# A change to a kernel

A Trainium2 kernel in raw Bass. Each change is traced through the code before it is run; then its result is given, and at the end why.

## The inputs

The reference program's inputs, by name, type and shape:

~~~text
x: float32 [4, 512, 512]
ctx_2048: float32 [4, 512, 512]
mask_BxS2_bk0: bool [4, 512]
L0_attn_q_w: float32 [512, 512]
L0_attn_q_b: float32 [512]
L0_attn_kv_w: float32 [1024, 512]
L0_attn_kv_b: float32 [1024]
L0_attn_o_w: float32 [512, 512]
L0_xattn_gamma: float32 []
L0_ffn_w_gate: float32 [2048, 512]
L0_ffn_w_up: float32 [2048, 512]
L0_ffn_w_down: float32 [512, 2048]
L1_attn_Wqkv: float32 [512, 1536]
L1_attn_bqkv: float32 [1536]
L1_attn_Wo: float32 [512, 512]
L1_attn_bo: float32 [512]
L1_ffn_gate_up_packed: int32 [2816, 64]
L1_ffn_gate_up_scales: float16 [4, 2816]
L1_ffn_down_packed: int32 [512, 176]
L1_ffn_down_scales: float16 [11, 512]
~~~

## The kernel

This version passes the check below. Parts that the changes do not touch are left out, as marked.

~~~python
from contextlib import ExitStack
import concourse.bass as bass
import numpy as np
from concourse import mybir
F32 = mybir.dt.float32
F32R = mybir.dt.float32r
BF16 = mybir.dt.bfloat16
F16 = mybir.dt.float16
I32 = mybir.dt.int32
U32 = mybir.dt.uint32
U8 = mybir.dt.uint8
U16 = mybir.dt.uint16
# ... lines 13 to 15 left out
P = 128
B, S, D = 4, 512, 512
NT = S // P
NF = D // P
LOWEST = -3.0e38
LN_EPS = 1e-5
ROUND = 1.5 * 2.0 ** 23
# ... lines 23 to 25 left out
        self.nc, self.tiles, self.names, self.stage, self.sems = nc, tiles, names, stage, []
    def sbuf(self, name, shape, dt=F32, side="left"):
        return self.tiles.enter_context(self.nc.sbuf_tensor(f"{self.stage}_{name}", shape, dt, side=side))
    def sem(self, name):
        self.sems.append(self.names.enter_context(self.nc.semaphore(f"{self.stage}_{name}")))
        return self.sems[-1]
# ... lines 32 to 38 left out
        for sem in self.sems:
# ... lines 40 to 47 left out
def transpose_tiles(pe, bank, source, ident, tiles=4):
    for k in range(tiles):
        last = pe.transpose(bank[:, k * P:(k + 1) * P], source[:, k, :], ident)
    return last
def split_matmuls(pe, bank, lhs, rhs, tiles, before=None):
# ... lines 53 to 56 left out
        last = pe.matmul(bank, lhs(a, k), rhs(c, k), start=n == 0, stop=n == len(steps) - 1)
# ... lines 58 to 60 left out
    for sem, value in waits:
# ... lines 62 to 64 left out
def wait_tile(eng, sem, b, t, per=1, k=None):
# ... lines 66 to 77 left out
        self.X, self.stats, self.mean_var = X, tiles.stats, tiles.mean_var
# ... lines 79 to 91 left out
    def scale(self, dve, b, tiles=range(NT)):
# ... lines 93 to 101 left out
        self.X, self.stats, self.mean_var = X, tiles.stats, tiles.mean_var
# ... lines 103 to 138 left out
        act.activation(self.tile(b, t), self.tile(b, t), ACT.Identity, bias=self.var[:, i:i + 1],
                       scale=self.rstd[:, i:i + 1]).then_inc(self.normed, 1)
# ... lines 141 to 149 left out
def rope_attention(nc, block, names, pairs, x_in, xT_in, qk_wT, v_w, o_wT, qk_bias, qk_bias_turned, v_bias, cos, sin, X, norm_tiles, banks, ident):
    NQ = 2 * NF
    with ExitStack() as ctx:
        m = Memory(nc, ctx, names, "rope")
        wT = m.sbuf("wT", [P, 2, NF, 2, D], F32R)
        xt = m.sbuf("xt", [P, NF, S])
        fold = m.sbuf("fold", [P, 2, NF, D], F32R)
        bias = m.sbuf("bias", [P, NQ])
        bias_turned = m.sbuf("bias_turned", [P, NQ])
        v_column = m.sbuf("v_column", [P, NF])
# ... lines 160 to 169 left out
        neg = m.sbuf("neg", [P, NT])
        total = m.sbuf("total", [P, NT])
        inverse = m.sbuf("inverse", [P, NT])
# ... lines 173 to 188 left out
        consts, v_loaded, o_loaded = (m.sem(n) for n in ("consts", "v_loaded", "o_loaded"))
# ... lines 190 to 198 left out
        v_ready, v_biased, v_high, v_low = (m.sem(n) for n in ("v_ready", "v_biased", "v_high", "v_low"))
        scores_ready, neg_ready, probs_ready, p_turned, p_high, p_low = (
            m.sem(n) for n in ("scores_ready", "neg_ready", "probs_ready", "p_turned", "p_high", "p_low"))
        out_ready, inverted = m.sem("out_ready"), m.sem("inverted")
# ... lines 203 to 244 left out
        def _(pool):
            def add(b, o):
# ... lines 247 to 468 left out
class TernaryWeights:
# ... lines 470 to 476 left out
        self.first = m.sbuf("first", [P, self.CHUNK], BF16, side="right")
        self.sums = m.sbuf("sums", [P, 3, 8], side="right")
# ... lines 479 to 483 left out
        self.ones_set, self.summed, self.totals, self.spread, self.measured, self.rated, self.clipped, self.kept = (
            m.sem(n) for n in ("ones_set", "summed", "totals", "spread", "measured", "rated", "clipped", "kept"))
# ... lines 486 to 492 left out
        columns = rows(sources[w])[:, :, c * D:(c + 1) * D] if w < 2 else rows(sources[w])[:, 4 * c:4 * c + 4]
# ... lines 494 to 501 left out
    def total(self, dve, of, n):
# ... lines 503 to 517 left out
    def shift_by_act(self, act, n):
        act.wait_ge(self.rated, n // 8 + 1)
        act.activation(self.chunks[n], self.chunks[n], ACT.Copy, scale=self.rate[:, n // 4:n // 4 + 1],
                       bias=ROUND).then_inc(self.shifted_by_act, 1)
# ... lines 522 to 535 left out
class HeadPairs:
# ... lines 537 to 539 left out
        self.ctx_in, self.X = ctx_in, X
# ... lines 541 to 568 left out
    def lows(self, pool, g):
# ... lines 570 to 576 left out
def head_attention(nc, block, names, past, pairs, start, ctxT_in, gamma_in, w_ternary, weights, X, norm_tiles, banks, ident):
    DH, NH = 64, 2
# ... lines 579 to 582 left out
    BY_ACT = (1, 3, 4, 6, 7)
# ... lines 584 to 589 left out
    with ExitStack() as ctx:
# ... lines 591 to 596 left out
        neg = m.sbuf("neg", [P, 2, TILES])
        total = m.sbuf("total", [P, 2, TILES])
        inverse = m.sbuf("inverse", [P, 2, TILES])
        spread = m.sbuf("spread", [P, 2, D])
# ... lines 601 to 607 left out
        scores_ready, neg_ready, probs_ready, p_turned, kept_by_act, kept_by_dve = (
            m.sem(n) for n in ("scores_ready", "neg_ready", "probs_ready", "p_turned", "kept_by_act", "kept_by_dve"))
        inverted, o_ready, spread_ready, spread_kept, scaled = (
            m.sem(n) for n in ("inverted", "o_ready", "spread_ready", "spread_kept", "scaled"))
# ... lines 612 to 646 left out
        def _(pool):
# ... lines 648 to 650 left out
            def add(g):
# ... lines 652 to 752 left out
        def _(pe):
            for n in range(ALL + TILES):
# ... lines 755 to 765 left out
                if g == MEANS and k == 3:
# ... lines 767 to 769 left out
                    pe.matmul(banks[7][:, 0:2], weights.ones[:], weights.sums2[:, 0:2], start=True,
                              stop=True).then_inc(weights.spread, 1)
                t = n - LAG
                if 0 <= t < ALL:
# ... lines 774 to 778 left out
                    transpose_tiles(pe, banks[3 + t % 2], probs[:, t % 4].rearrange("p (l q) -> p l q", l=NF),
                                    ident).then_inc(p_turned, 1)
                if g >= 1 and k in (4, 6):
# ... lines 782 to 794 left out
                    if f0 == 2:
                        last.then_inc(o_ready, 1)
                        pe.wait_ge(gamma_ready, 1)
                        pe.wait_ge(inverted, j + 1)
                        if j >= 1:
                            pe.wait_ge(spread_kept, j)
                        if g == MEANS:
                            pe.wait_ge(weights.measured, 1)
                        for qq in range(NF):
                            for hh in range(NH):
                                at = slice(DH * hh, DH * hh + DH)
                                one = inverse[:, j % 2, hh * NF + qq:hh * NF + qq + 1].to_broadcast([P, DH])
                                last = pe.matmul(banks[7][at, qq * P:(qq + 1) * P], one, gamma_eye[:], start=True, stop=True)
                        last.then_inc(spread_ready, 1)
            start.turn_q(pe, 0)
        return Past(norm, names, m.sems)
class TernaryStart:
# ... lines 812 to 818 left out
        self.weights, self.hadamard, self.X, self.banks, self.ident = weights, hadamard, X, banks, ident
# ... lines 820 to 835 left out
    def quantized(self, dve, t):
        i = slice(t % NT, t % NT + 1)
        x = self.X[:, t // NT, t % NT, :]
        if t == 0:
            dve.tensor_copy(self.eye16[:], self.ident).then_inc(self.eye_ready, 1)
# ... lines 841 to 844 left out
        dve.reciprocal(self.rate[:, i], self.step_x[:, i]).then_inc(self.rated, 1)
        dve.tensor_scalar(self.steps[:, t % NT], self.weights.mean[:, 0:2], self.step_x[:, i], None, ALU.mult)
        dve.wait_ge(self.rated, t + 1)
        dve.tensor_scalar(self.q32[:], x, self.rate[:, i], ROUND, ALU.mult, ALU.add).then_inc(self.q_shifted, 1)
# ... lines 849 to 853 left out
    def turn_q(self, pe, t, bank=None):
# ... lines 855 to 860 left out
    def keep_q(self, act, t, bank=None):
        act.wait_ge(self.q_turned, t + 1)
        source = (self.banks[5][:] if bank is None else bank).bitcast(BF16)
        act.activation(self.qT[:, t % 2].rearrange("p f n -> p (f n)"), source[:, 0:D], ACT.Copy).then_inc(self.qT_ready, 1)
class CausalStart:
    DH, GH = 32, 4
# ... lines 867 to 871 left out
    def __init__(self, nc, names, begin, top, gpsimd_copies, wqkv, qk_bias, X, banks, ident):
        m = self.m = Memory(nc, None, names, "causal_start")
        self.nc, self.begin, self.end, self.top, self.bottom = nc, begin, begin, top, top
        self.wqkv, self.qk_bias, self.X, self.banks, self.ident = wqkv, qk_bias, X, banks, ident
        GH = self.GH
        self.wH, self.wL = self.right("wH", [P, NF, 3 * D]), self.right("wL", [P, NF, 3 * D])
        self.raw = nc.alloc_sbuf_tensor_at("causal_raw", [P, NF, 3 * D], F32, offset=self.bottom)
        self.xT = self.right("xT", [P, 2, NF, S])
        self.qk = self.left("qk", [P, 2, 2, S], F32R)
# ... lines 881 to 890 stand in the diff
        self.bias_loaded, self.warmed, self.masks, self.scaled_bias = (
            m.sem(n) for n in ("bias_loaded", "warmed", "masks", "scaled_bias"))
# ... lines 893 to 895 left out
    def left(self, name, shape, dt=F32):
        size = -(-int(np.prod(shape[1:])) * 4 // 32) * 32
        self.end += size
        return self.nc.alloc_sbuf_tensor_at(f"causal_{name}", shape, dt, offset=self.end - size)
# ... lines 900 to 911 left out
    def load_bias(self, sp):
        sp.dma_start(self.bias[:], self.qk_bias).then_inc(self.bias_loaded, 16)
# ... lines 914 to 933 left out
    def warm(self, act):
        act.wait_ge(self.bias_loaded, 16)
        act.activation(self.extra[:, 0:1], self.bias[:, 0:1], ACT.Exp).then_inc(self.warmed, 1)
    def scale_bias(self, dve):
        dve.wait_ge(self.warmed, 1)
        dve.tensor_scalar(self.bias[:, 0:NF], self.bias[:, 0:NF], self.SCALE, None, ALU.mult).then_inc(self.scaled_bias, 1)
    def turn_x(self, pe, f):
        transpose_tiles(pe, self.banks[f], self.X[:, 0][:, :, f * P:(f + 1) * P], self.ident).then_inc(self.x_turned, 1)
    def x_highs(self, act, f):
        act.wait_ge(self.x_turned, f + 1)
        act.activation(self.xT[:, 0, f], self.banks[f][:], ACT.Copy).then_inc(self.x_high, 1)
# ... lines 945 to 950 left out
        w, at = (self.wH, self.wL), slice(j * D, j * D + P)
# ... lines 952 to 954 left out
    def high(self, act, G, j, bank):
# ... lines 956 to 958 left out
        if G:
            for copies in self.stacked[j]:
                act.wait_ge(copies, 16 * 3 * self.GH // 2 * G)
        act.activation(self.qk[:, j, 0], bank[:], ACT.Identity, bias=self.column(G, j)).then_inc(self.qk_high, 1)
    def low(self, dve, G, j, bank):
        dve.wait_ge(self.qk_high, 2 * G + j + 1)
        dve.scalar_tensor_tensor(out=self.qk[:, j, 1], in0=bank[:], scalar=self.column(G, j),
                                 in1=self.qk[:, j, 0].bitcast(F32), op0=ALU.add, op1=ALU.subtract).then_inc(self.qk_low, 1)
    def stack(self, eng, G, j, by):
        DH, to = self.DH, (self.qS, self.kS)[j]
        eng.wait_ge(self.qk_low, 2 * G + j + 1)
        for c, part in enumerate(self.PARTS[j]):
            for h in (2 * by, 2 * by + 1):
                eng.dma_start(to[DH * c:DH * c + DH, G % 2, h].bitcast(F32),
                              self.qk[DH * h:DH * h + DH, j, part].bitcast(F32)).then_inc(self.stacked[j][by], 16)
    def masked_above(self, pool):
        ones = self.qk[:, 1, 1].bitcast(F32)[:, 0:P]
        pool.memset(self.lowest[:], self.MASKED).then_inc(self.masks, 1)
# ... lines 977 to 981 left out
        pool.tensor_copy(self.mask[:], ones).then_inc(self.masks, 1)
def ternary_ffn(nc, block, names, past, start, then, w_ternary, weights, X, norm_tiles, banks, ident):
# ... lines 984 to 990 left out
    with ExitStack() as ctx:
# ... lines 992 to 1328 left out
        def _(pe):
# ... lines 1330 to 1392 left out
            def step(t):
                gate_up(t, 0)
                if t == 2:
                    pe.wait_ge(weights.totals, 2)
                    pe.matmul(banks[4][:, 0:1], weights.ones[:], weights.sums2[:, 2:3], start=True,
                              stop=True).then_inc(weights.spread, 1)
# ... lines 1399 to 1428 left out
            then.project(pe, 1)
            down(LAST - 1)
# ... lines 1431 to 1437 stand in the diff
    MASKED = first.MASKED
    TILE = (3, 3, 3, 3, 2, 2, 2, 2, 1, 1, 0)
    FIRST = (0, 1, 2, 3, 0, 1, 2, 3, 0, 2, 0)
    HEADS = (1, 1, 1, 1, 1, 1, 1, 1, 2, 2, 4)
    UNITS = ((3, 0), (3, 1), (3, 2), (3, 3), (2, 0), (2, 1), (2, 2), (1, 0), (1, 1), (0, 0))
    NU = len(UNITS) + 1
    ROW = (0, 4, 7, 9)
    TURN = (5, 6, 7, 8, 9, 10, 11, 12, 13, 14, 15)
    BY_ACT = (1, 3, 4, 5, 7, 8, 9)
# ... lines 1447 to 1451 left out
    SUMS = 3
    TURN_X = ((5, 7), (6, 6), (8, 6), (9, 7))
    COPIES = 16 * 3 * GH // 2
    LATER = (NT - 1) * GH
    with ExitStack() as ctx:
# ... lines 1457 to 1472 stand in the diff
        flat = pT[:].rearrange("p r h t -> p (r h t)")
        bo = spread[:]
        at_tile = (None, 7 * GH * P, 4 * GH * P, 0)
        def probs_of(i):
            if i == 0:
                return probs_of(2)[:, :, 0:P]
            return probs[:, at_tile[i]:at_tile[i] + (i + 1) * GH * P].rearrange("p (h s) -> p h s", h=GH)
# ... lines 1480 to 1496 stand in the diff
            b, at = divmod(n - OUT, NF * STEPS)
            t, half = divmod(at, STEPS)
# ... lines 1499 to 1506 left out
        def unit_kept(n):
            G, u = divmod(n, NU)
            first = sum(one in BY_ACT for one in range(u))
            if u in BY_ACT:
                return kept_by_act, G * len(BY_ACT) + first + 1
            return kept_by_dve, G * (NU - len(BY_ACT)) + u - first + 1
# ... lines 1513 to 1518 left out
        def stack(eng, G, j, by):
# ... lines 1520 to 1522 left out
            first.stack(eng, G, j, by)
        @block.sync
        def _(sp):
            stack(sp, 0, 0, 0)
            stack(sp, 0, 1, 0)
# ... lines 1528 to 1534 stand in the diff
                stack(sp, G, 1, 0)
                if G == NF + 5:
                    past.clear(sp, norm.var_ready)
            sp.wait_ge(qk_ready, 2 * GROUPS)
            start.load(sp)
        @block.gpsimd
        def _(pool):
            past.over(pool)
# ... lines 1543 to 1549 stand in the diff
            first.kv_lows(pool, 9)
            stack(pool, 1, 1, 1)
            first.kv_lows(pool, 11)
            for G in range(1, GROUPS + 1):
                b, g = divmod(G, NF)
                if G % NF in (2, 0):
# ... lines 1556 to 1561 left out
                    for t in (0, 1) if G % NF else (2, 3):
                        pool.tensor_tensor(X[:, past_b, t, :], X[:, past_b, t, :], o_bias[:], ALU.add).then_inc(biased, 1)
# ... lines 1564 to 1570 left out
        def _(act):
            past.over(act)
            def x_highs(b, f, bank):
                act.wait_ge(x_turned, b * NF + f + 1)
                act.activation(xT[:, 0, f], banks[bank][:], ACT.Copy).then_inc(x_high, 1)
            def keep(G, u):
                act.wait_ge(p_turned, G * NU + u + 1)
                act.wait_ge(values_done, G)
                i, j = UNITS[u]
                act.activation(pT[:, ROW[j] + i - j].rearrange("p h t -> p (h t)"), banks[3 + (G * NU + u) % 2][:],
                               ACT.Copy).then_inc(kept_by_act, 1)
            def keep_v(b, t):
                act.wait_ge(v_ready, b * NT + t + 1)
                act.wait_ge(values_done, b * NF)
                act.activation(v[:, t], banks[6 + t % 2][:], ACT.Copy).then_inc(v_kept, 1)
            def exps(n):
# ... lines 1587 to 1589 left out
                if i == 0:
                    act.wait_ge(p_turned, G * NU + 5)
                elif G:
                    act.wait_ge(p_turned, (G - 1) * NU + (None, 9, 10, 4)[i])
                for one in range(heads):
                    at = columns.start + one
                    act.activation(probs_of(i)[:, h + one], view[:, one], ACT.Exp, bias=neg[:, G % 2, at:at + 1],
# ... lines 1597 to 1605 stand in the diff
                act.activation(spread[:], banks[7][:], ACT.Copy).then_inc(spread_kept, 1)
            for n in range(GROUPS * STEPS + 10):
                G, k = divmod(n, STEPS)
                b, g = divmod(G, NF)
                for u in BY_ACT:
                    if (k - TURN[u] - 1) % STEPS == 0 and 0 <= (n - TURN[u] - 1) // STEPS < GROUPS:
                        keep((n - TURN[u] - 1) // STEPS, u)
                if G + 1 < GROUPS and k - late(G + 1) in (PROJECT[0][-1] + 1, PROJECT[1][-1] + 1):
                    first.high(act, G + 1, (PROJECT[0][-1] + 1, PROJECT[1][-1] + 1).index(k - late(G + 1)), bank_of(G + 1, (PROJECT[0][-1] + 1, PROJECT[1][-1] + 1).index(k - late(G + 1))))
# ... lines 1615 to 1626 stand in the diff
                if G >= 1 and k == 0:
                    own_weights(G - 1)
        @block.vector
        def _(dve):
# ... lines 1631 to 1635 left out
            def keep(G, u):
                dve.wait_ge(p_turned, G * NU + u + 1)
                dve.wait_ge(values_done, G)
                i, j = UNITS[u]
                dve.tensor_copy(pT[:, ROW[j] + i - j].rearrange("p h t -> p (h t)"),
                                banks[3 + (G * NU + u) % 2][:]).then_inc(kept_by_dve, 1)
            def cover(n):
# ... lines 1643 to 1645 left out
                if heads == 1:
                    dve.copy_predicated(own_tile[:, 0], mask[:], lowest[:, 0:1].to_broadcast([P, P])).then_inc(masked, 1)
                else:
                    dve.copy_predicated(own_tile, mask[:].unsqueeze(1).to_broadcast([P, heads, P]),
                                        lowest[:, 0:1].unsqueeze(1).to_broadcast([P, heads, P])).then_inc(masked, 1)
            def tops(n):
# ... lines 1652 to 1654 left out
                if i == NT - 1:
                    dve.tensor_reduce(neg[:, G % 2, columns], view, AX, ALU.max, negate=True).then_inc(neg_ready, 1)
                else:
                    dve.tensor_reduce(neg[:, G % 2, columns], view, AX, ALU.max, negate=True).then_inc(tops_ready, 1)
                if n + 1 < GROUPS * STEPS:
                    cover(n + 1)
                if i < NT - 1:
                    dve.wait_ge(tops_ready, G * (STEPS - GH) + k - GH + 1)
                    dve.tensor_scalar(neg[:, G % 2, columns], neg[:, G % 2, columns], -MASKED, None,
                                      ALU.min).then_inc(neg_ready, 1)
            def invert(G):
# ... lines 1666 to 1672 stand in the diff
                old = total[:, G % 2]
# ... lines 1674 to 1689 stand in the diff
                if G >= SLOTS:
                    dve.wait_ge(out_ready, ((G - SLOTS) // NF + 1) * NT)
                dve.tensor_tensor(oT[:, G % SLOTS], banks[5][:], spread[:], ALU.mult).then_inc(o_scaled, 1)
# ... lines 1693 to 1699 stand in the diff
                dve.tensor_tensor(X[:, b, t, :], banks[5][:], X[:, b, t, :], ALU.add).then_inc(norm.summed, 1)
            cover(0)
            for n in range(GROUPS * STEPS + 11):
# ... lines 1703 to 1721 left out
                    past.norm.scale(dve, 0, B * NT - 4 + n)
                if n == 7:
# ... lines 1724 to 1735 stand in the diff
                    invert(G - 1)
                if half == 2:
# ... lines 1738 to 1744 left out
            for t in range(NT):
                dve.wait_ge(out_ready, (B - 1) * NT + t + 1)
                dve.tensor_tensor(X[:, B - 1, t, :], banks[6 + t % 2][:], X[:, B - 1, t, :], ALU.add).then_inc(norm.summed, 1)
        @block.tensor
        def _(pe):
            w = (wH, wL)
            def turn_x(b, f, bank):
# ... lines 1752 to 1754 left out
                if bank == 7:
                    pe.wait_ge(spread_kept, b * NF - (3 if f == 0 else 2))
                elif f > 1:
                    pe.wait_ge(x_low, b * NF + f)
                transpose_tiles(pe, banks[bank], X[:, b][:, :, f * P:(f + 1) * P], ident).then_inc(x_turned, 1)
            def project(G, j, n):
                at = slice(j * D + G % NF * P, j * D + (G % NF + 1) * P)
                a, c = PASSES[n]
                if n == 0:
                    if G < NF:
                        first.wait_split(pe, j, G)
                    pe.wait_ge(x_high, (G // NF + 1) * NF)
                    pe.wait_ge(x_low, G // NF * NF + 3)
                    if bank_of(G, j) is banks[7]:
                        pe.wait_ge(spread_kept, max(G - 2, 0))
# ... lines 1770 to 1773 left out
                    if G % NF == 2 and j == 0:
                        pe.wait_ge(v_kept, G // NF * NT + 3)
# ... lines 1776 to 1781 left out
            def project_v(b, t):
                if b == 0:
                    first.wait_split(pe, 2, NF - 1)
                if t % 2:
                    pe.wait_ge(spread_kept, b * NF)
                else:
                    pe.wait_ge(qk_low, 2 * (b * NF + 2))
                if t >= 2:
                    pe.wait_ge(v_kept, b * NT + t - 1)
                split_matmuls(pe, banks[6 + t % 2][:], lambda a, k: xT[:, a, k, t * P:(t + 1) * P],
                              lambda a, k: w[a][:, k, 2 * D:3 * D], NF).then_inc(v_ready, 1)
            def sum_values(b):
                pe.wait_ge(v_kept, (b + 1) * NT)
                if b == 0:
                    pe.wait_ge(bias_kept, 1)
                pe.wait_ge(o_scaled, b * NF)
# ... lines 1798 to 1804 stand in the diff
                view, i, h, heads, _ = tile(n)
                if k == 0:
                    for copies in q_stacked + k_stacked:
                        pe.wait_ge(copies, COPIES * (G + 1))
                if n >= 3:
                    pe.wait_ge(probs_ready, exps_done(n - 3))
                for one in range(heads):
                    last = pe.matmul(view[:, one], qS[0:3 * DH, G % 2, h + one, i * P:(i + 1) * P],
                                     kS[0:3 * DH, G % 2, h + one, 0:(i + 1) * P], start=True, stop=True)
                last.then_inc(scores_ready, 1)
            def turn(G, u):
                n = G * NU + u
                i, j = UNITS[u]
                pe.wait_ge(probs_ready, G * NT * GH + GH * (NT - i))
                if n >= 2:
                    pe.wait_ge(*unit_kept(n - 2))
# ... lines 1821 to 1840 stand in the diff
                    pe.wait_ge(norm.summed, (b - 1) * NT)
                for j in range(NT):
                    for h in range(GH):
                        last = pe.matmul(banks[5][DH * h:DH * h + DH, j * P:], v[:, j, g * P + DH * h:g * P + DH * h + DH],
                                  pT[:, ROW[j]:ROW[j] + NT - j, h], start=j == 0, stop=False, skip_group_check=True)
                last.then_inc(values_done, 1)
# ... lines 1847 to 1856 stand in the diff
                    pe.wait_ge(v_kept, (G // NF + 1) * NT)
# ... lines 1858 to 1866 stand in the diff
                    pe.wait_ge(o_scaled, (b + 1) * NF + (t if b + 1 < B else 0))
                    if b + 1 == B and t >= 2:
                        pe.wait_ge(norm.summed, b * NT + t - 1)
                for k in (2 * half, 2 * half + 1):
                    last = pe.matmul(banks[bank][:], oT[:, (b * NF + k) % SLOTS, t * P:(t + 1) * P], w_o[:, k], start=k == 0, stop=k == NF - 1)
                if half:
# ... lines 1873 to 1879 stand in the diff
            score(0)
            past.over(pe)
# ... lines 1882 to 1898 stand in the diff
                        tail(G - 1)
                    if k == SPREAD:
                        spread_inverse(G - 1)
                if G + 1 < GROUPS:
# ... lines 1903 to 1922 left out
        return Past(norm, names, m.sems + first.m.sems)
GU = 1408
NI = GU // P
class Fp4Weights:
# ... lines 1927 to 1971 left out
    def unpack(self, act, i):
        act.wait_ge(self.packed, i + 1)
        act.activation(self.values[:, :, i], self.bits[:, i % 2].bitcast(F16), ACT.Copy, scale=self.UNPACK).then_inc(self.unpacked, 1)
    def sort(self, act, b, t, X):
        act.activation(self.x_sorted[:, t].rearrange("p (g n j) -> p g n j", g=self.NG, n=4),
                       X[:, b, t, :].rearrange("p (g j n) -> p g n j", g=self.NG, n=4), ACT.Copy).then_inc(self.sorted_x, 1)
class MemoryStart:
    def __init__(self, nc, names, ctx_in, ctxT_in, mask_in, X, banks, ident):
        m = self.m = Memory(nc, None, names, "start")
        self.ctx_in, self.ctxT_in, self.mask_in, self.X, self.banks, self.ident = ctx_in, ctxT_in, mask_in, X, banks, ident
# ... lines 1982 to 1986 left out
        self.mask = self.place("mask", [P, S], U8)
# ... lines 1988 to 2002 left out
    def load_mask(self, sp, b):
        sp.dma_start(self.mask[:], self.mask_in[b].to_broadcast([P, S])).then_inc(self.mask_loaded, 16)
# ... lines 2005 to 2022 left out
def memory_attention(nc, block, names, past, start, weights, then, fp4_in, X, norm_tiles, banks, ident):
# ... lines 2024 to 2032 left out
    with ExitStack() as stack:
        m = Memory(nc, stack, names, "memory")
        start.room(m)
        raw_turned, raw, mask, drop, xT = start.raw_turned, start.raw, start.mask, start.drop, start.xT
# ... lines 2037 to 2044 left out
        neg = m.sbuf("neg", [P, NT])
        warmed = m.sbuf("warmed", [P, 1])
        total = m.sbuf("total", [P, NT])
        inverse = m.sbuf("inverse", [P, NT])
# ... lines 2049 to 2054 left out
        scores_ready, tops_ready, neg_ready, probs_ready, p_turned, p_high, p_low = (
            m.sem(n) for n in ("scores_ready", "tops_ready", "neg_ready", "probs_ready", "p_turned", "p_high", "p_low"))
        inverted, factors, read = (m.sem(n) for n in ("inverted", "factors", "read"))
# ... lines 2058 to 2188 left out
        def _(dve):
# ... lines 2190 to 2220 left out
            def add(s):
# ... lines 2222 to 2258 left out
        def _(pe):
# ... lines 2260 to 2271 left out
            def score(s):
                b = s // NT
                pe.wait_ge(x_low, s + 1)
                pe.wait_ge(key_low, NF * (b + 1))
                if s >= 2:
                    pe.wait_ge(tops_ready, s - 1)
                split_matmuls(pe, banks[2 + s % 2][:], lambda a, k: xT[:, s % 2, a, k], lambda a, k: keys[b % 2][:, a, k],
                              NF).then_inc(scores_ready, 1)
# ... lines 2280 to 2316 left out
        self.weights, self.d_packed, self.d_scales, self.banks, self.ident = weights, d_packed, d_scales, banks, ident
# ... lines 2318 to 2343 left out
def fp4_ffn(nc, block, names, past, start, weights, out, X, norm_tiles, banks, ident):
# ... lines 2345 to 2347 left out
    STEPS = B * NI
# ... lines 2349 to 2351 left out
    with ExitStack() as stack:
# ... lines 2353 to 2362 left out
        inverse = m.sbuf("inverse", [P, NT])
        sums, distances = m.sbuf("sums", [P, NT]), m.sbuf("distances", [P, NT])
# ... lines 2365 to 2459 left out
        def _(act):
# ... lines 2461 to 2466 left out
            def first(n):
# ... lines 2468 to 2534 left out
        def _(dve):
# ... lines 2536 to 2581 left out
            def add(k):
# ... lines 2583 to 2716 left out
def decoder_kernel(nc, ins, out):
    with ExitStack() as ctx:
        X = ctx.enter_context(nc.sbuf_tensor("X", [P, B, NT, D], F32))
        eye = ctx.enter_context(nc.sbuf_tensor("eye", [P, P], F32))
        norm_tiles = [NormTiles(nc, ctx, n) for n in range(2)]
        banks = [ctx.enter_context(nc.psum_tensor(f"bank{n}", [P, 512], F32)) for n in range(8)]
        ident = eye[:]
        eye_ready = ctx.enter_context(nc.semaphore("eye_ready"))
        gpsimd_copies = [ctx.enter_context(nc.semaphore(f"{x}_stacked_by_gpsimd")) for x in "qk"]
        with nc.Block() as block:
# ... lines 2727 to 2743 left out
            with ExitStack() as shared:
# ... lines 2745 to 2754 left out
                causal_start = CausalStart(nc, causal_names, ternary_start.begin, top, gpsimd_copies, i["wqkv"], i["causal_bias"], X, banks, ident)
                ternary = ternary_ffn(nc, block, ternary_names, heads, ternary_start, causal_start, w_ternary, weights, X, norm_tiles[0], banks, ident)
                heads.names.close()
            ternary.sems += weights.m.sems + ternary_start.m.sems
# ... lines 2759 to 2765 stand in the diff
                weights = Fp4Weights(nc, shared, names())
                fp4_in = (i["gu_packed"], i["gu_scales"])
                fp4_names = names()
                fp4_start = Fp4Start(nc, fp4_names, weights, i["d_packed"], i["d_scales"], banks, ident)
                memory = memory_attention(nc, block, memory_names, causal, start, weights, fp4_start, fp4_in, X, norm_tiles[0], banks, ident)
# ... lines 2771 to 2779 left out
def rope_tables():
# ... lines 2781 to 2783 left out
    cos, sin = np.cos(angles).astype(np.float32), np.sin(angles).astype(np.float32)
    return np.concatenate([cos, cos]), np.concatenate([-sin, sin])
def hadamard(n):
    h = np.ones((1, 1), np.float32)
    while h.shape[0] < n:
# ... lines 2789 to 2803 stand in the diff
    gu_order = np.stack([order, order + GU], axis=1).reshape(-1)
    gu_halfwords = ca(a["L1_ffn_gate_up_packed"]).view(np.uint16)[gu_order]
    d_halfwords = ca(a["L1_ffn_down_packed"]).view(np.uint16).T
    d_rows = [np.arange(P), P + np.arange(P)] + [
        np.concatenate([2 * P + np.arange(96), 2 * P + 32 * j + np.arange(32)]) for j in range(3)]
    d_groups = np.stack([r[::32] // 32 for r in d_rows])
    return {
# ... lines 2811 to 2814 left out
        "x": ca(a["x"]), "xT": ca(a["x"].transpose(0, 2, 1)),
        "ctx": ca(a["ctx_2048"]), "ctxT": ca(a["ctx_2048"].transpose(0, 2, 1)),
        "gamma": ca(a["L0_xattn_gamma"]).reshape(1, 1),
        "w_gate": ca(a["L0_ffn_w_gate"].T), "w_up": ca(a["L0_ffn_w_up"].T), "w_down": ca(a["L0_ffn_w_down"].T),
# ... lines 2819 to 2825 stand in the diff
        "v_bias": ca(a["L0_attn_kv_b"][D:].reshape(NF, P).T), "cos": ca(cos), "sin": ca(sin),
    }
def kernel(**inputs):
# ... lines 2829 to 2835 stand in the diff
    decoder_kernel(nc, ins, out)
    result = run_bass_kernel_spmd(nc, [{f"in_{name}": a for name, a in arrays.items()}], core_ids=[0])
    return result.results[0]["out"]
~~~

## The check

Each version is built for the chip and then run in the instruction-level simulator with its race detector on. The run must end, and the outputs must be finite and agree with the reference within bounds. A version can fail by a data race, a semaphore race, a deadlock, NaN or inf, wrong values, a read of memory that it has not written, or a refusal by the build. The simulator fills memory that was never written with NaN and refuses most reads of bytes that still belong to an earlier tile.

## Change 1, to the kernel above

~~~diff
--- before.py
+++ after.py
@@ -881,10 +881,7 @@
         self.bias, self.extra = self.left("bias", [P, 2 * NF]), self.left("extra", [P, NT * GH])
         self.mask, self.lowest = self.left("mask", [P, P], I32), self.left("lowest", [P, 1])
         self.neg, self.total = self.left("neg", [P, 2, NT * GH]), self.left("total", [P, 2, NT * GH])
-        self.weight = self.left("weight", [P, (NT - 1) * NT * GH])
-        self.count, self.inverse = self.left("count", [P, NT * GH]), self.left("inverse", [P, NT * GH])
-        self.v_column, self.weightT = self.left("v_column", [P, NF]), self.left("weightT", [P, (NT - 1) * P])
-        self.step_in = self.left("step_in", [P, NT - 1, (NT - 1) * GH])
+        self.count, self.v_column = self.left("count", [P, NT * GH]), self.left("v_column", [P, NF])
         self.end = begin + TernaryStart.SIZE
         self.qS, self.kS = self.left("qS", [P, 2, GH, S], F32R), self.left("kS", [P, 2, GH, S], F32R)
         self.w_loaded = [m.sem(f"w_loaded_{n}") for n in range(len(self.PIECES))]
@@ -1431,7 +1428,7 @@
             turn_y(LAST)
             down(LAST)
         return Past(norm, names, m.sems)
-def causal_attention(nc, block, names, past, first, start, v_bias, wo, bo_row, later, own_head, X, norm_tiles, banks, ident):
+def causal_attention(nc, block, names, past, first, start, v_bias, wo, bo_row, later, own_head, inverse_head, low_rows, X, norm_tiles, banks, ident):
     DH, GH = first.DH, first.GH
     GROUPS = B * NF
     STEPS = 11
@@ -1457,16 +1454,18 @@
         m = Memory(nc, ctx, names, "causal")
         first.room(m)
         wH, wL, xT, qS, kS = first.wH, first.wL, first.xT, first.qS, first.kS
-        mask, lowest, neg, total, weight = first.mask, first.lowest, first.neg, first.total, first.weight
-        count, extra, inverse, v_column, wT = first.count, first.extra, first.inverse, first.v_column, first.weightT
-        step_in = first.step_in
+        mask, lowest, neg, total = first.mask, first.lowest, first.neg, first.total
+        count, extra, v_column = first.count, first.extra, first.v_column
+        step_in = m.sbuf("step_in", [P, NT - 1, P])
+        own, of_head, lows = m.sbuf("own", [P, P]), m.sbuf("of_head", [P, P], F32R), m.sbuf("lows", [P, 2])
+        cols, cols_top = m.sbuf("cols", [P, P]), m.sbuf("cols_top", [P, P], F32R)
+        colsT = m.sbuf("colsT", [P, P], F32R)
         w_o = m.sbuf("w_o", [P, NF, D])
         o_bias = m.sbuf("o_bias", [P, D])
         v = m.sbuf("v", [P, NT, D])
         probs = m.sbuf("probs", [P, GH * 9 * P])
         pT = m.sbuf("pT", [P, 10, GH, P])
-        tails_own = m.sbuf("tails_own", [64, D])
-        tails, own = tails_own[0:LATER], tails_own[32:32 + LATER]
+        tails = m.sbuf("tails", [P, D], F32R)
         spread = m.sbuf("spread", [P, S])
         oT = m.sbuf("oT", [P, SLOTS, S])
         norm = Norm(m, X, norm_tiles)
@@ -1480,17 +1479,19 @@
         wo_loaded, consts, counts, bias_ready, bias_kept, biased = (
             m.sem(n) for n in ("wo_loaded", "consts", "counts", "bias_ready", "bias_kept", "biased"))
         x_turned, x_high, x_low, qk_ready, qk_low = first.x_turned, first.x_high, first.x_low, first.qk_ready, first.qk_low
-        v_ready, v_kept, sums_ready, tails_kept = (m.sem(n) for n in ("v_ready", "v_kept", "sums_ready", "tails_kept"))
+        v_ready, v_kept, sums_ready, tails_ready, tails_high, tails_kept = (
+            m.sem(n) for n in ("v_ready", "v_kept", "sums_ready", "tails_ready", "tails_high", "tails_kept"))
         (q_stacked, k_stacked) = first.stacked
         scores_ready, masked, tops_ready, neg_ready, probs_ready, p_turned, kept_by_act, kept_by_dve = (
             m.sem(n) for n in ("scores_ready", "masked", "tops_ready", "neg_ready", "probs_ready", "p_turned",
                                "kept_by_act", "kept_by_dve"))
-        weights_ready, counted, wholed, inverted, spread_ready, spread_kept = (
-            m.sem(n) for n in ("weights_ready", "counted", "wholed", "inverted", "spread_ready", "spread_kept"))
+        weights_ready, counted, wholed, inverted, cols_high, spread_ready, spread_kept, table_ready = (
+            m.sem(n) for n in ("weights_ready", "counted", "wholed", "inverted", "cols_high", "spread_ready", "spread_kept",
+                               "table_ready"))
         values_done, o_ready, o_scaled, out_ready = (m.sem(n) for n in ("values_done", "o_ready", "o_scaled", "out_ready"))
         later_tiles = slice(0, LATER)
-        padded = weight[:, 0:(NT - 1) * LATER].rearrange("p (i c) -> p i c", c=LATER)
-        own_columns = weight[:].rearrange("p (i c) -> p i c", c=LATER + GH)[:, :, 0:GH]
+        copies_of = cols[:].rearrange("p (i c h) -> p i c h", i=NT, h=GH)
+        own_columns, inverse_columns = copies_of[:, 0:NT - 1, 0:3], copies_of[:, :, 3:5]
         def by_tile(columns):
             return columns.rearrange("p (i h) -> p i h", h=GH)
         def out_at(n):
@@ -1528,7 +1529,7 @@
             past.over(sp)
             sp.dma_start(w_o[:], rows(wo)).then_inc(wo_loaded, 16)
             for to, source in ((v_column[:], v_bias), (bo, bo_row.to_broadcast([P, D])),
-                               (step_in[:], later[:, :, 0:LATER]), (own, own_head[0:LATER])):
+                               (step_in[:], later), (own[:], own_head), (oT[:, 0, 0:P], inverse_head), (lows[:], low_rows)):
                 sp.dma_start(to, source).then_inc(consts, 16)
             for G in range(1, GROUPS):
                 stack(sp, G, 0, 0)
@@ -1543,7 +1544,7 @@
             past.norm.root(pool, 0, B * NT - 1)
             for i in range(NT):
                 pool.memset(count[:, i * GH:(i + 1) * GH], float(P * (NT - 1 - i))).then_inc(counts, 1)
-            pool.memset(weight[:], 0.0).then_inc(counts, 1)
+            pool.memset(cols[:], 0.0).then_inc(counts, 1)
             for n in (4, 5, 6, 7):
                 first.kv_lows(pool, n)
             stack(pool, 1, 0, 1)
@@ -1597,9 +1598,18 @@
                                    accum_out=total[:, G % 2, at:at + 1]).then_inc(probs_ready, 1)
             def own_weights(G):
                 act.wait_ge(*((counted, G) if G else (counts, NT + 1)))
-                act.activation(own_columns, by_tile(neg[:, G % 2, later_tiles]), ACT.Exp,
-                               bias=lowest[:, 0:1]).then_inc(weights_ready, 1)
+                act.wait_ge(p_turned, G * NU)
+                act.activation(own_columns, by_tile(neg[:, G % 2, later_tiles]).unsqueeze(2).to_broadcast([P, NT - 1, 3, GH]),
+                               ACT.Exp, bias=lowest[:, 0:1]).then_inc(weights_ready, 1)
+            def col_highs(G):
+                act.wait_ge(p_turned, (G + 1) * NU)
+                act.wait_ge(spread_ready, G)
+                act.activation(cols_top[:], banks[3 + ((G + 1) * NU - 1) % 2][:, 0:P], ACT.Copy).then_inc(cols_high, 1)
+            def tail_highs(b):
+                act.wait_ge(tails_ready, b + 1)
+                act.activation(tails[:], spread[:], ACT.Copy).then_inc(tails_high, 1)
             def keep_spread(G):
+                act.wait_ge(tails_kept, G // NF + 1)
                 act.wait_ge(spread_ready, G + 1)
                 if G >= 1:
                     act.wait_ge(o_scaled, G)
@@ -1615,12 +1625,19 @@
                 for f in range(NF):
                     if b + 1 < B and n - b * NF * STEPS == 2 * STEPS + TURN_X[f][0] + 1:
                         x_highs(b + 1, f, TURN_X[f][1])
+                if G >= 1 and k == TURN[NU - 1] + 1 - STEPS:
+                    col_highs(G - 1)
                 if G >= 1 and k == SPREAD + 1:
                     keep_spread(G - 1)
                 if G < GROUPS:
                     exps(n)
+                if g == 1 and k == SUMS + 1 and G < GROUPS:
+                    tail_highs(b)
                 if n < 8:
                     first.w_highs(act, n + 4)
+                if n == 8:
+                    act.wait_ge(consts, 16 * 6)
+                    act.activation(of_head[:], oT[:, 0, 0:P], ACT.Copy).then_inc(table_ready, 1)
                 for t in range(NT):
                     if g == (VALUE[t] + 1) // STEPS and k == (VALUE[t] + 1) % STEPS and G < GROUPS:
                         keep_v(b, t)
@@ -1666,7 +1683,7 @@
                 if G == 0:
                     dve.wait_ge(counts, NT + 1)
                 dve.wait_ge(weights_ready, G + 1)
-                dve.tensor_tensor(by_tile(extra[:, later_tiles]), own_columns, by_tile(count[:, later_tiles]),
+                dve.tensor_tensor(by_tile(extra[:, later_tiles]), own_columns[:, :, 0], by_tile(count[:, later_tiles]),
                                   ALU.mult).then_inc(counted, 1)
                 dve.wait_ge(counted, G + 1)
                 dve.wait_ge(probs_ready, (G + 1) * NT * GH)
@@ -1674,16 +1691,15 @@
                 dve.tensor_tensor(old[:, later_tiles], old[:, later_tiles], extra[:, later_tiles],
                                   ALU.add).then_inc(wholed, 1)
                 dve.wait_ge(wholed, G + 1)
-                if G >= 1:
-                    dve.wait_ge(spread_ready, G)
-                dve.reciprocal(inverse[:], old).then_inc(inverted, 1)
+                dve.wait_ge(p_turned, G * NU)
+                dve.reciprocal(inverse_columns, by_tile(old).unsqueeze(2).to_broadcast([P, NT, 2, GH])).then_inc(inverted, 1)
             def keep_bias():
                 dve.wait_ge(bias_ready, 1)
                 dve.tensor_tensor(o_bias[:], banks[5][:], bo, ALU.add).then_inc(bias_kept, 1)
-            def keep_weights(G):
-                dve.wait_ge(p_turned, (G + 1) * NU)
-                dve.wait_ge(o_ready, G)
-                dve.tensor_copy(wT[0:LATER], banks[3 + ((G + 1) * NU - 1) % 2][0:LATER, 0:(NT - 1) * P]).then_inc(kept_by_dve, 1)
+            def col_lows(G):
+                dve.wait_ge(cols_high, G + 1)
+                dve.scalar_tensor_tensor(colsT[:], cols_top[:].bitcast(F32), lows[:, 0:1],
+                                         banks[3 + ((G + 1) * NU - 1) % 2][:, 0:P], ALU.mult, ALU.add).then_inc(kept_by_dve, 1)
             def scale_output(G):
                 dve.wait_ge(spread_kept, G + 1)
                 dve.wait_ge(o_ready, G + 1)
@@ -1693,7 +1709,12 @@
             def keep_tails(b):
                 dve.wait_ge(sums_ready, b + 1)
                 dve.wait_ge(o_ready, b * NF)
-                dve.tensor_tensor(tails, banks[5][0:LATER], own, ALU.mult).then_inc(tails_kept, 1)
+                dve.tensor_tensor(spread[:].rearrange("p (g c) -> p g c", g=NF), banks[5][:].rearrange("p (g c) -> p g c", g=NF),
+                                  own[:].unsqueeze(1).to_broadcast([P, NF, P]), ALU.mult).then_inc(tails_ready, 1)
+            def tail_lows(b):
+                dve.wait_ge(tails_high, b + 1)
+                dve.scalar_tensor_tensor(tails[:], tails[:].bitcast(F32), lows[:, 1:2], spread[:], ALU.mult,
+                                         ALU.add).then_inc(tails_kept, 1)
             def add_output(b, t):
                 dve.wait_ge(biased, (b + 1) * NT)
                 dve.wait_ge(out_ready, b * NT + t + 1)
@@ -1724,12 +1745,14 @@
                     keep_bias()
                 if g == 1 and k == SUMS + 1 and G < GROUPS:
                     keep_tails(b)
+                if g == 1 and k == SUMS + 2 and G < GROUPS:
+                    tail_lows(b)
                 for f in range(NF):
                     if b + 1 < B and n - b * NF * STEPS == 2 * STEPS + TURN_X[f][0] + 1:
                         x_lows(b + 1, f, TURN_X[f][1])
                 if G >= 1:
                     if k == TURN[NU - 1] + 1 - STEPS:
-                        keep_weights(G - 1)
+                        col_lows(G - 1)
                     if k == SPREAD + 2:
                         scale_output(G - 1)
                 if G >= 1 and k == INVERT:
@@ -1798,7 +1821,7 @@
                 if b:
                     pe.wait_ge(norm.summed, (b - 1) * NT + 1)
                 for j in range(NT - 1):
-                    last = pe.matmul(banks[5][0:LATER], step_in[:, j], v[:, j + 1], start=j == 0, stop=j == NT - 2)
+                    last = pe.matmul(banks[5][:], step_in[:, j], v[:, j + 1], start=j == 0, stop=j == NT - 2)
                 last.then_inc(sums_ready, 1)
             def score(n):
                 G, k = divmod(n, STEPS)
@@ -1821,20 +1844,19 @@
                 for h in range(GH):
                     last = pe.transpose(banks[3 + n % 2][:, h * P:(h + 1) * P], probs_of(i)[:, h, j * P:(j + 1) * P], ident)
                 last.then_inc(p_turned, 1)
-            def turn_weights(G):
+            def turn_columns(G):
                 n = G * NU + NU - 1
                 pe.wait_ge(weights_ready, G + 1)
+                pe.wait_ge(inverted, G + 1)
                 pe.wait_ge(*unit_kept(n - 2))
-                for i in range(NT - 1):
-                    last = pe.transpose(banks[3 + n % 2][0:LATER, i * P:(i + 1) * P], padded[:, i], ident)
-                last.then_inc(p_turned, 1)
+                pe.transpose(banks[3 + n % 2][:, 0:P], cols[:], ident).then_inc(p_turned, 1)
             def values(G):
                 b, g = divmod(G, NF)
                 pe.wait_ge(*unit_kept(G * NU + 8))
                 pe.wait_ge(*unit_kept(G * NU + 9))
                 pe.wait_ge(v_kept, (b + 1) * NT)
                 pe.wait_ge(o_scaled, G)
-                pe.wait_ge(tails_kept, b + 1)
+                pe.wait_ge(tails_ready, b + 1)
                 if b and g:
                     pe.wait_ge(norm.summed, (b - 1) * NT + g + 1)
                 if b >= 2 and g == 0:
@@ -1847,10 +1869,16 @@
             def tail(G):
                 g = G % NF
                 pe.wait_ge(*unit_kept(G * NU + NU - 1))
-                pe.matmul(banks[5][:, 0:(NT - 1) * P], tails[:, g * P:(g + 1) * P], wT[0:LATER], start=False, stop=True,
-                          skip_group_check=True).then_inc(o_ready, 1)
+                pe.wait_ge(tails_kept, G // NF + 1)
+                for i in range(NT - 1):
+                    rows_of = slice(DH * i, DH * i + DH)
+                    last = pe.matmul(banks[5][:, i * P:(i + 1) * P], tails[rows_of, g * P:(g + 1) * P], colsT[rows_of], start=False,
+                                     stop=i == NT - 2, skip_group_check=True)
+                last.then_inc(o_ready, 1)
             def spread_inverse(G):
-                pe.wait_ge(inverted, G + 1)
+                pe.wait_ge(*unit_kept(G * NU + NU - 1))
+                if G == 0:
+                    pe.wait_ge(table_ready, 1)
                 pe.wait_ge(spread_kept, G)
                 pe.wait_ge(qk_low, min(2 * (G + 3), 2 * GROUPS))
                 if G % NF == 0:
@@ -1858,9 +1886,8 @@
                 if G % NF == 1 and G // NF + 1 < B:
                     pe.wait_ge(x_low, (G // NF + 1) * NF + 1)
                 for i in range(NT):
-                    for h in range(GH):
-                        one = inverse[:, i * GH + h:i * GH + h + 1].to_broadcast([P, DH])
-                        last = pe.matmul(banks[7][DH * h:DH * h + DH, i * P:(i + 1) * P], one, ident, start=True, stop=True)
+                    rows_of = slice(DH * i, DH * i + DH)
+                    last = pe.matmul(banks[7][:, i * P:(i + 1) * P], of_head[rows_of], colsT[rows_of], start=True, stop=True)
                 last.then_inc(spread_ready, 1)
             def output(b, t, bank, half):
                 if half == 0:
@@ -1873,7 +1900,7 @@
                     last.then_inc(out_ready, 1)
             def fold_bias():
                 pe.wait_ge(wo_loaded, 16)
-                pe.wait_ge(consts, 16 * 4)
+                pe.wait_ge(consts, 16 * 6)
                 for k in range(NF):
                     last = pe.matmul(banks[5][:], v_column[:, k:k + 1].to_broadcast([P, P]), w_o[:, k], start=k == 0, stop=k == NF - 1)
                 last.then_inc(bias_ready, 1)
@@ -1882,17 +1909,17 @@
             for n in range(GROUPS * STEPS + 9):
                 G, k = divmod(n, STEPS)
                 b, g = divmod(G, NF)
-                if n + 1 < GROUPS * STEPS:
-                    score(n + 1)
                 past_b, t, half = out_at(n)
                 if half < 2:
                     output(past_b, t, 5, half)
+                if n + 1 < GROUPS * STEPS:
+                    score(n + 1)
                 for u in range(NU - 1):
                     if (k - TURN[u]) % STEPS == 0 and 0 <= (n - TURN[u]) // STEPS < GROUPS:
                         turn((n - TURN[u]) // STEPS, u)
                 if G >= 1:
                     if k == TURN[NU - 1] - STEPS:
-                        turn_weights(G - 1)
+                        turn_columns(G - 1)
                     if k == VALUES:
                         values(G - 1)
                     if k == TAIL:
@@ -2759,7 +2786,7 @@
             memory_names = names()
             start = MemoryStart(nc, memory_names, i["ctx"], i["ctxT"], i["mask"], X, banks, ident)
             causal = causal_attention(nc, block, causal_names, ternary, causal_start, start, i["causal_v_bias"], i["wo"], i["bo"],
-                                      i["later"], i["own_head"], X, norm_tiles[1], banks, ident)
+                                      i["later"], i["own_head"], i["inverse_head"], i["low_rows"], X, norm_tiles[1], banks, ident)
             ternary.names.close()
             weight_names.close()
             with ExitStack() as shared:
@@ -2789,15 +2816,23 @@
         h = np.block([[h, h], [h, -h]])
     return h
 def causal_tables():
-    later, own_head = np.zeros((P, NT - 1, P), np.float32), np.zeros((P, D), np.float32)
-    for i in range(NT - 1):
+    later, own_head, inverse_head = np.zeros((P, NT - 1, P), np.float32), np.zeros((P, P), np.float32), np.zeros((P, P), np.float32)
+    low_rows = np.zeros((P, 2), np.float32)
+    for i in range(NT):
         for h in range(4):
-            later[:, i:, i * 4 + h] = 1
-            own_head[i * 4 + h] = np.arange(D) // 32 % 4 == h
-    return later, own_head
+            for copy in range(5):
+                row = 32 * i + 4 * copy + h
+                if copy < 3 and i < NT - 1:
+                    later[:, i:, row] = 1
+                    own_head[row] = np.arange(P) // 32 == h
+                if copy >= 3:
+                    inverse_head[row] = np.arange(P) // 32 == h
+                low_rows[row, 0] = -1.0 if copy in (2, 4) else 0.0
+                low_rows[row, 1] = -1.0 if copy == 1 else 0.0
+    return later, own_head, inverse_head, low_rows
 def lay_out(a):
     cos, sin = (np.stack([t * np.float32(P ** -0.5), t], axis=1) for t in rope_tables())
-    later, own_head = causal_tables()
+    later, own_head, inverse_head, low_rows = causal_tables()
     ca = np.ascontiguousarray
     qk_bias = np.concatenate([a["L0_attn_q_b"], a["L0_attn_kv_b"][:D]]).reshape(2 * NF, P)
     order = hidden_order()
@@ -2819,7 +2854,7 @@
         "hadamard": hadamard(P),
         "wqkv": ca(a["L1_attn_Wqkv"]), "causal_bias": ca(a["L1_attn_bqkv"][:2 * D].reshape(2 * NF, P).T),
         "causal_v_bias": ca(a["L1_attn_bqkv"][2 * D:].reshape(NF, P).T), "wo": ca(a["L1_attn_Wo"]),
-        "bo": ca(a["L1_attn_bo"][None]), "later": later, "own_head": own_head,
+        "bo": ca(a["L1_attn_bo"][None]), "later": later, "own_head": own_head, "inverse_head": inverse_head, "low_rows": low_rows,
         "mask": ca(a["mask_BxS2_bk0"])[:, None],
         "q_wT": ca(a["L0_attn_q_w"].T), "k_wT": ca(a["L0_attn_kv_w"][:D].T), "v_w": ca(a["L0_attn_kv_w"][D:]), "o_wT": ca(a["L0_attn_o_w"].T),
         "qk_bias": ca(qk_bias.T), "qk_bias_turned": ca(np.roll(qk_bias, P // 2, axis=1).T),
@@ -2829,7 +2864,7 @@
     from concourse.bacc import Bacc
     from concourse.bass_utils import run_bass_kernel_spmd
     arrays = lay_out({name: np.asarray(value) for name, value in inputs.items()})
-    nc = Bacc("TRN2", target_bir_lowering=False, num_devices=1, dynamic_dma_scratch_size=8192)
+    nc = Bacc("TRN2", target_bir_lowering=False, num_devices=1, dynamic_dma_scratch_size=4096)
     ins = {name: nc.dram_tensor(f"in_{name}", a.shape, mybir.dt.from_np(a.dtype), kind="ExternalInput").ap()
            for name, a in arrays.items()}
     out = nc.dram_tensor("out", (B, S, D), F32, kind="ExternalOutput").ap()
~~~

### Trace

1. The hunks in order.
- `CausalStart`: drops `weight`, `inverse`, `weightT`, `step_in`.
- Signature: adds `inverse_head`, `low_rows`.
- New tiles: `step_in` [P,3,128], `own`, `cols` (F32), `of_head`, `cols_top`, `colsT` (F32R), `lows` [P,2]; `tails` becomes [P,512] F32R.
- New semaphores: `tails_ready`, `tails_high`, `cols_high`, `table_ready`. Views of `cols`: column 32i+4c+h.
- SP: six loads on `consts`, one into `oT[:, 0, 0:P]`. Pool: memset of `cols`.
- ScalarE: `own_weights` writes three copies; new `col_highs`, `tail_highs`, `of_head` copy; `keep_spread` waits on `tails_kept`.
- VectorE: `invert` writes `cols`; `col_lows` replaces `keep_weights`; `keep_tails` writes `spread`; new `tail_lows`.
- TensorE: `sum_values` fills 128 partitions of bank 5; `turn_columns`; `values` waits on `tails_ready`; `tail` is 3 matmuls into bank 5; `spread_inverse` is 4 into bank 7; `consts` wait 96; `output` moves before `score`.
- Host tables; DMA scratch 8192 to 4096.

2. Space. The added tiles take 1536 + 6×512 − 512 + 32 = 4128 bytes per partition (`step_in`; `own`, `of_head`, `cols`, `cols_top`, `colsT`; `lows`). `tails` takes 2048 as `tails_own` did. The scratch gives back 4096. The total cannot be formed, because `first.room` and `SLOTS` are left out.

3. Does `consts` count right? Six DMAs give 96, and both printed waits ask for `16 * 6`, the full count. `step_in` and `own` are read behind `bias_kept`, which follows `bias_ready` and so `fold_bias`. `lows` is first read behind `tails_high` or `cols_high`, raised by ScalarE after its wait at `n == 8`. Can `scale_output(0)` overwrite `oT[:, 0]` before the `of_head` copy? It waits on `spread_kept` 1, which needs `spread_ready` 1, which needs `pe.wait_ge(table_ready, 1)`. That wait closes it.

4. Is `cols` ordered? 128 = 4×8×4, so c has 8 values: 0:3 from ScalarE for i<3, 3:5 from VectorE, the rest zero from the memset, covered by `(counts, NT + 1)` at G=0. `turn_columns(G)` is unit 11G+10 and raises `p_turned` to 11(G+1): 11 at G=0, 88 at G=7, 176 at G=15. Both writers of group G wait for `p_turned, G * NU`, which is the previous transpose. The transpose waits on `weights_ready` and `inverted` at G+1. Reads and rewrites are ordered both ways.

5. Bank 3 + n%2 after `turn_columns`. G=0 gives n=10, bank 3; G=1 gives n=21, bank 4. ScalarE reads it after `p_turned` 11(G+1); VectorE reads it only after `cols_high, G + 1`, so the two never share the bank. `unit_kept(10)` is `kept_by_dve` at 10−7+1 = 4, which `col_lows` raises as `keep_weights` did. The rewrite of `cols_top` and `colsT` stands behind `act.wait_ge(spread_ready, G)`, raised after `unit_kept` of group G−1 and by the last matmul that reads `colsT` there. `tail(G-1)` is also covered by `p_turned`, since MATMULs complete in program order. The removed `dve.wait_ge(o_ready, G)` is therefore replaced.

6. Can `turn_columns` wait for ever? It stands at k=4 and now needs `inverted`; `col_lows` stands at k=5 on VectorE, before `invert` within one trip. `INVERT` is in lines left out, so this cannot be settled.

7. `spread` as scratch. `keep_tails(b)` writes it after `sums_ready` b+1. `sum_values` waits on `bias_kept` (last read of `bo`) at b=0 and on `o_scaled, b * NF` (4, 8, 12) later, so the earlier readers are finished. ScalarE reads it after `tails_ready`, VectorE after `tails_high`. `keep_spread(4b)` overwrites it only after `tails_kept, G // NF + 1`. `tails` is rewritten behind `dve.wait_ge(o_ready, b * NF)`, and `tail` waits on `tails_kept`. Bank 5 is released to `values` by `tails_ready`, raised by its reader. No gap appears here.

8. Values. Row 32i+4c+h: `low_rows[:,1]` is −1 at c=1, `low_rows[:,0]` at c=2 and 4. Rows of `tails` are high, low, high; rows of `colsT` are high, high, low; their sum is the three-term product. `tails` is zero at c≥3 through `own`, which masks the inverse rows. `of_head` is nonzero only at c=3,4 and adds the high and low inverse. `later[:, i:, row]` selects the same tiles as before. In bank 5 the bits set by `values` at j=0 cover all 512 columns, so `start=False` adds. The arithmetic matches.

9. Operands. The broadcast patterns have three free dims. `col_lows` and `keep_tails` each take one PSUM input. All SBUF inputs of the VectorE instructions start at partition 0. Matmul operands start at 0, 32, 64, 96, positions the Trainium skill, "TensorE: Matmul & The Clock Gate", lists as tile positions. On float32r in 32-row tiles the Trainium skill does not say.

10. Do the new matmuls share a bank across row tiles? In `tail`: `pe.matmul(banks[5][:, i * P:(i + 1) * P], tails[rows_of, ...], colsT[rows_of], ...)`.
- i=0: operands on partitions 0–31, output bank 5, partitions 0–127, columns 0–127.
- i=1: operands on 32–63, the same bank and partitions, columns 128–255.
- i=2: operands on 64–95, columns 256–383.
`spread_inverse` does the same in bank 7 with i=0..3, the last on 96–127. No wait lies inside either loop; only `last` carries an increment. The page cited in step 9 states that K=32 matmuls in distinct row groups run concurrently, a few nanoseconds apart, so order of start and end does not separate them. The Trainium skill, "PSUM — Partial Sum Buffer", states that different row tiles may not access one bank at once, that software must synchronise them, and that two such writes into one bank and quadrant raised the collision error at four or more columns. Here each writes 128 columns on all four quadrants. The old `tail` was one matmul, and the old `spread_inverse` used K=128 with column tiles only, which that page allows. The new loops are unordered writes to one bank, first reached at G=0.

11. The swap of `output` and `score`. `output` uses bank 5 with its own waits; `score(n + 1)` waits on `probs_ready` and the stacking semaphores. The slots of `out_at` are left out; the printed waits show no cycle from the swap.

12. Weighing. The semaphore chains close in steps 3 to 7 and the values agree. Space, `INVERT`, the smaller scratch and float32r row tiles rest on unseen lines or unstated builder behaviour; a refusal there would come first but nothing printed shows one. The fault of step 10 is present on every schedule, in `tail(0)` and `spread_inverse(0)`. The forecast is a PSUM bank conflict between row tiles, with a build refusal and a pass as the lesser outcomes.

Verdict before the run: it fails with a data race (chance of passing: 30 in 100).

### Result

The version failed with a data race.

~~~text
PsumBankConflict: PSUM bank conflict (core 0): PE WRITE(bank5) and the earlier PE WRITE(bank5) both use PSUM bank 5, partitions 0-31, and nothing orders them: the earlier instruction is PE instruction #3903 and engine PE is only synchronized with PE instructions through #3877. PSUM collision: two Tensor Engine matmuls from different row tiles (stationary operands at SBUF partitions 0 and 32, tiling mode 32x128) write the same PSUM bank quadrant (partitions 0-127 and 0-127) without ordering. The PE array runs different row tiles of one tiling mode concurrently; on trn2 this is NRT error 1004 (PSUM_COLLISION) at 4 or more fp32 columns per matmul and silently wrong sums at 1-2 columns.
Prior Instruction I-13717 :  PE Matmult wait:S[causal_tails_kept]>=1 out=[dt.float32@bank5_set:[[512, 128], [1, 128]]] in=[dt.float32r@causal_colsT_set:[[128, 32], [1, 128]], dt.float32r@causal_tails_set:[[512, 32], [1, 128]]] start_tensor_calc=False stop_tensor_calc=False tile_size=(32, 128) tile_position=(0, 0) 
Current Instruction I-13718 :  PE Matmult out=[dt.float32@bank5_set+128:[[512, 128], [1, 128]]] in=[dt.float32r@causal_colsT_set+4096:[[128, 32], [1, 128]], dt.float32r@causal_tails_set+16384:[[512, 32], [1, 128]]] start_tensor_calc=False stop_tensor_calc=False tile_size=(32, 128) tile_position=(32, 0) 
~~~

## Trying a fix

Step 10 found this. I-13717 and I-13718 are `tail(0)` at i=0 and i=1: `tails` and `colsT` from partitions 0 and 32, both into bank 5. Each matmul needs a wait on its predecessor's completion, there and in the same loop of `spread_inverse`.

~~~diff
--- before.py
+++ after.py
@@ -1490,4 +1490,5 @@
                                "table_ready"))
         values_done, o_ready, o_scaled, out_ready = (m.sem(n) for n in ("values_done", "o_ready", "o_scaled", "out_ready"))
+        tail_rows, spread_rows = m.sem("tail_rows"), m.sem("spread_rows")
         later_tiles = slice(0, LATER)
         copies_of = cols[:].rearrange("p (i c h) -> p i c h", i=NT, h=GH)
@@ -1873,6 +1874,10 @@
                 for i in range(NT - 1):
                     rows_of = slice(DH * i, DH * i + DH)
+                    if i:
+                        pe.wait_ge(tail_rows, G * (NT - 2) + i)
                     last = pe.matmul(banks[5][:, i * P:(i + 1) * P], tails[rows_of, g * P:(g + 1) * P], colsT[rows_of], start=False,
                                      stop=i == NT - 2, skip_group_check=True)
+                    if i < NT - 2:
+                        last.then_inc(tail_rows, 1)
                 last.then_inc(o_ready, 1)
             def spread_inverse(G):
@@ -1888,5 +1893,9 @@
                 for i in range(NT):
                     rows_of = slice(DH * i, DH * i + DH)
+                    if i:
+                        pe.wait_ge(spread_rows, G * (NT - 1) + i)
                     last = pe.matmul(banks[7][:, i * P:(i + 1) * P], of_head[rows_of], colsT[rows_of], start=True, stop=True)
+                    if i < NT - 1:
+                        last.then_inc(spread_rows, 1)
                 last.then_inc(spread_ready, 1)
             def output(b, t, bank, half):
~~~

Every row tile now starts after the previous one has completed. `tail` adds 2 increments per G and waits for 2G+1 and 2G+2; `spread_inverse` adds 3 and waits for 3G+1 to 3G+3. Each wait follows its increment on the same engine, so neither can deadlock. Two more semaphores are needed. The main risk is a fault in the later groups or the values that this conflict hid; the build and the first `tail` were already reached. Chance of passing: 80 in 100.

The patched version passed the check.

The pass confirms both loops in the simulator; the patched version was not run on a chip. The patch cures the fault: the three matmuls of `tail` and the four of `spread_inverse` now run one after another within each loop. It gives up only their overlap and keeps the row tiles. "Every row tile" in the forecast is too wide, since i=0 gets no new wait. No run tested the `spread_inverse` waits alone.

## Why change 1 failed

The rule that decides it is the PSUM page's, cited in step 10: different row tiles may not write one bank and quadrant at once, and software must order them. Each matmul writes 128 columns, above the four at which that page reports error 1004, so a chip is exposed too.

The trace in hindsight. Step 10 decided it, and it holds. In step 9, the broadcast of `own` in `keep_tails`, `[P, NF, P]`, has two free dims, not three.

Steps 2, 6 and 11 rested on left-out lines. The 32 bytes for `lows` in step 2 were a guess at padding, and "the last matmul that reads `colsT`" in step 5 depends on the unprinted `TAIL` and `SPREAD`. Step 12 says that the semaphore chains close in steps 3 to 7, but step 6 had left its own chain open.

The build accepted the space, the 4096 scratch and float32r 32-row tiles. The patched version keeps `turn_columns`, the swap and the tables, so its pass settles the doubts on deadlock and values for the simulator only.

To carry over. When a change slices matmul operands to start at different partitions (0, 32, 64, 96), check whether any two matmuls of different row tiles of one tiling mode, consecutive or not, write the same PSUM bank and quadrant with no completion wait or explicit drain between them. Disjoint columns and program order do not separate row tiles of one tiling mode. Where each output spans all four quadrants, as here, different banks, a wait or an explicit drain between them, or one full-height matmul will do.
